# A change to a kernel

A Trainium2 kernel in raw Bass. Each change is traced through the code before it is run; then its result is given, and at the end why.

## The inputs

From the reference program:

~~~python
kernel_name = 'mk_xattn_ffn_d1_seqx_r8_77ffc2'
~~~

The reference program's inputs, by name, type and shape:

~~~text
x: float32 [64, 64, 128]
ctx_1024: float32 [64, 64, 128]
L0_xattn_igate_kernel: float32 [384, 4]
L0_xattn_igate_bias: float32 [4]
L0_xattn_fgate_kernel: float32 [384, 4]
L0_xattn_fgate_bias: float32 [4]
L0_xattn_outnorm_scale: float32 [128]
L0_ffn_Wqkv: float32 [6, 128, 3072]
L0_ffn_q_scale: float32 [6, 64]
L0_ffn_k_scale: float32 [6, 64]
L0_ffn_Wo: float32 [6, 1024, 128]
L0_ffn_ln_g: float32 [6, 128]
L0_ffn_ln_b: float32 [6, 128]
L0_ffn_W1: float32 [6, 128, 682]
L0_ffn_b1: float32 [6, 682]
L0_ffn_W2: float32 [6, 341, 128]
L0_ffn_b2: float32 [6, 128]
~~~

## The kernel

This version passes the check below. Parts that the changes do not touch are left out, as marked.

~~~python
from contextlib import ExitStack
import numpy as np
import concourse.bass as bass
from concourse import mybir
F32 = mybir.dt.float32
F32R = mybir.dt.float32r
BF16 = mybir.dt.bfloat16
I32 = mybir.dt.int32
ALU = mybir.AluOpType
ACT = mybir.ActivationFunctionType
AX_X = mybir.AxisListType.X
NSEQ, S, D = 64, 64, 128
NPAIR = NSEQ // 2
TOK = 2 * S
NTOK = NSEQ * S
NTILE = NPAIR
NQUAD = NTILE // 2
DEPTH, HEADS, DH = 6, 16, 64
INNER = HEADS * DH
XH = 4
XD = D // XH
FF = 341
FCH = [128, 128, FF - 256]
WINDOW = 32
NVEC = 9
MASKED = -1.0e30
MAGIC = float(0x5F3759DF)
WCOL = [0, INNER, 512, INNER + 512, 2 * INNER, 2 * INNER + 512]
UNITS = 8
LSTEPS, GSTEPS, ASTEPS, BSTEPS, BNORM = 8, 4, 6, 24, 16
SSTEPS = 14
def constants():
    half = np.arange(0, DH, 2, dtype=np.float64)
    inv_freq = 1.0 / 10000.0 ** (half / DH)
    t = np.arange(S, dtype=np.float64)
    freqs = np.concatenate([t[:, None] * inv_freq[None]] * 2, -1)
    base = (half + 0.4 * DH) / (1.4 * DH)
    scale = np.concatenate([base[None] ** ((t - S // 2) / (WINDOW // 2))[:, None]] * 2, -1)
    sign = np.where(np.arange(DH) < DH // 2, -1.0, 1.0)[None]
    rot = np.stack([8 * np.cos(freqs) * scale, 8 * sign * np.sin(freqs) * scale,
                    np.cos(freqs) / scale, sign * np.sin(freqs) / scale], 1)
    rot = np.tile(rot, (2, 1, 1)).astype(np.float32).reshape(TOK, 4 * DH)
    i, j = np.arange(S)[:, None], np.arange(S)[None]
    band = np.where((j <= i) & (j >= i - WINDOW), 0.0, MASKED).astype(np.float32)
    band = np.tile(band, (2, 8))
    causal = np.tile(np.where(i <= j, 0.0, MASKED).astype(np.float32), (2, 1))
    return rot, band, causal
def transformer_program(nc, x, ctx_in, wgate, bgate, outnorm, wqkv, qscale, kscale, wo, w1, w2, vec,
                        rot_c, band_c, causal_c, out):
    with ExitStack() as stack:
        def sb(name, shape, dt=F32):
            return stack.enter_context(nc.sbuf_tensor(name, shape, dt))
        def bank(name):
            return stack.enter_context(nc.psum_tensor(name, [128, 512], F32))
        def sem(name):
            return stack.enter_context(nc.semaphore(name))
        QKV = [bank("qkv0"), bank("qkv1")]
        TP = [bank("tp0"), bank("tp1")]
        SC = [bank("sc0"), bank("sc1")]
        OT = [bank("ot0"), bank("ot1")]
        SCX = [SC[0], SC[1], QKV[0], QKV[1]]
        xtok = sb("xtok", [128, NTOK])
        xT = sb("xT", [128, NTOK])
        ident = sb("ident", [128, 128])
        identb = sb("identb", [128, 128], BF16)
        cst = sb("cst", [128, 4])
        rot_base = sb("rot_base", [128, 4 * DH])
# ... lines 68 to 103 left out
        fsq = sb("fsq", [128, 256])
        fln = sb("fln", [128, 256])
        frs = sb("frs", [128, 256])
        fxn = sb("fxn", [128, 256])
        fh = sb("fh", [128, 3, 256])
        ctok = arena[:, 0:4096]
        xlT = arena[:, 4096:8192]
        wg = sb("wg", [128, 3, 8])
        wg_kv = sb("wg_kv", [128, 8])
        bg = sb("bg", [128, 8])
        onorm = sb("onorm", [128, D])
        causal = sb("causal", [128, S])
        gtok = sb("gtok", [128, NPAIR, 8])
        gpk = sb("gpk", [128, 8, 128])
        gro = sb("gro", [128, 8, 128])
        a_tok = sb("a_tok", [128, 128])
        em_tok = sb("em_tok", [128, 128])
        st_x = sb("st_x", [128, 512])
        st_c = sb("st_c", [128, 512])
        st_v = sb("st_v", [128, 16, 33])
        st_sel = sb("st_sel", [128, 16])
        st_em = sb("st_em", [128, 16])
        st_a = sb("st_a", [128, 16])
        st_xT = sb("st_xT", [128, 512])
        st_cT = sb("st_cT", [128, 512])
        gexp = sb("gexp", [128, 1024])
        hmix = sb("hmix", [128, 512])
        psq = sb("psq", [128, 512])
        psm = sb("psm", [128, 12, 16])
        ld_x, ld_ctx, ld_small = sem("ld_x"), sem("ld_ctx"), sem("ld_small")
        ld_wqkv, ld_wo, ld_ffn = sem("ld_wqkv"), sem("ld_wo"), sem("ld_ffn")
        stored = sem("stored")
        const_made, const_init = sem("const_made"), sem("const_init")
        small_ready = sem("small_ready")
        norm_step, gate_step, scan_step, first_step, second_step = map(
            sem, ("norm_step", "gate_step", "scan_step", "first_step", "second_step"))
        ctx_staged, kept, scored, staged, mixed = map(sem, ("ctx_staged", "kept", "scored", "staged", "mixed"))
        x1_mm, x1_kept = sem("x1_mm"), sem("x1_kept")
        qkv_mm, t_mm, s_mm, pt_mm, pv_mm, wo_mm = map(sem, ("qkv_mm", "t_mm", "s_mm", "pt_mm", "pv_mm", "wo_mm"))
        centre_mm, var_mm, w1_mm, w2_mm = map(sem, ("centre_mm", "var_mm", "w1_mm", "w2_mm"))
        qk_sq, qkv_evac, qkt_evac, e_exp, pt_evac, ot_evac = map(
            sem, ("qk_sq", "qkv_evac", "qkt_evac", "e_exp", "pt_evac", "ot_evac"))
        fsq_done, fln_done, frs_done, gelu_done, whi_done = map(
            sem, ("fsq_done", "fln_done", "frs_done", "gelu_done", "whi_done"))
        ss_red, newton, qn_ready, u_ready, s_max, s_sub, e_sum, e_inv = map(
            sem, ("ss_red", "newton", "qn_ready", "u_ready", "s_max", "s_sub", "e_sum", "e_inv"))
        resid, xs_half, xs_ready, fx_ready, fn_step, fxn_ready, h_ready, ffn_done = map(
            sem, ("resid", "xs_half", "xs_ready", "fx_ready", "fn_step", "fxn_ready", "h_ready", "ffn_done"))
        wlo_done, tabs_ready, vec_ready = sem("wlo_done"), sem("tabs_ready"), sem("vec_ready")
        t_done, rot_ready, pn_ready = sem("t_done"), sem("rot_ready"), sem("pn_ready")
        end_mm, end_add = sem("end_mm"), sem("end_add")
        ST = [psm[:, k, :] for k in range(12)]
        HALVES = (slice(0, 64), slice(64, 128))
        def bc(ap, n):
            return ap.unsqueeze(2).broadcast_to([ap.shape[0], ap.shape[1], n])
        def mid(ap, n):
            return ap.unsqueeze(1).broadcast_to([ap.shape[0], n, ap.shape[1]])
        def g3(ap, n):
            return ap.rearrange("p (a n) -> p a n", n=n)
        def views(k, width):
            cols = bass.ds(k * width, width) if not isinstance(k, int) else slice(k * width, k * width + width)
            return xT[0:64, cols], g3(xT[64:128, cols], S)[:, :, 0:S - 1]
        def late(t):
            return g3(t[64:128, :], S)[:, :, 1:S]
        block = stack.enter_context(nc.Block())
        @block.sync
        def _(sp):
            xv = x.rearrange("(p t) d -> t p d", t=TOK)
            cv = ctx_in.rearrange("(p t) d -> t p d", t=TOK)
            for k in range(2):
                sl = slice(k * 2048, (k + 1) * 2048)
                sp.dma_start(g3(xtok[:, sl], D), xv[:, k * 16:(k + 1) * 16, :]).then_inc(ld_x, 16)
                sp.dma_start(g3(ctok[:, sl], D), cv[:, k * 16:(k + 1) * 16, :]).then_inc(ld_ctx, 16)
            sp.dma_start(wg[:], wgate.rearrange("(k p) g -> p k g", p=128)).then_inc(ld_small, 16)
            sp.dma_start(bg[:], bgate.partition_broadcast(128)).then_inc(ld_small, 16)
# ... lines 179 to 207 left out
        def _(pool):
# ... lines 209 to 217 left out
            def rotate(n, i, first=False):
                tab = tabs[:, (i % 2) * 2 * DH:(i % 2) * 2 * DH + DH]
                pool.wait_ge(qn_ready, 4 * n + i + 1)
                if not first:
                    pool.wait_ge(t_mm, 4 * n + i - 3)
                gps.tensor_tensor(g3(tr[:, i, :], DH), g3(qn[:, i, :], DH), mid(tab, 8), ALU.mult).then_inc(t_done, 1)
                pool.wait_ge(t_done, 4 * n + i + 1)
                pool.wait_ge(u_ready, 4 * n + i + 1)
                gps.tensor_tensor(tr[:, i, :], tr[:, i, :], ur[:, i, :], ALU.add).then_inc(rot_ready, 1)
            def normalise(m, g):
                pool.wait_ge(e_inv, 2 * m + g + 1)
                gps.tensor_tensor(g3(es[:, g, :], S), g3(es[:, g, :], S), bc(sinv[:, g, :], S),
                                  ALU.mult).then_inc(pn_ready, 1)
            def step(n, a=True, b=True, first=False):
                if b:
                    normalise(n - 1, 0)
                if a:
                    rotate(n, 0, first)
                    rotate(n, 1, first)
                if b:
                    normalise(n - 1, 1)
                if a:
                    rotate(n, 2, first)
                    rotate(n, 3, first)
# ... lines 242 to 248 left out
        def _(pe):
            mm = nc.tensor.matmul
            def carry_wait(col=0):
                mm(OT[0][:, col:col + 1], identb[:], identb[:, 0:1], start=True, stop=True)
            def stage_transposes(u, first=False):
                pe.wait_ge(norm_step, LSTEPS * u + LSTEPS)
                pe.wait_ge(ctx_staged, u + 1)
                if not first:
                    pe.wait_ge(kept, u)
                for bk, src in zip(TP, (st_x, st_c)):
                    for k in range(4):
                        last = nc.tensor.transpose(bk[:, k * 128:(k + 1) * 128], src[:, k * 128:(k + 1) * 128], ident[:])
                last.then_inc(gate_step, 1)
            def gate_products(u):
                pe.wait_ge(gate_step, GSTEPS * u + 2)
                for k in range(4):
                    mm(SC[0][:, 8 * k:8 * k + 8], st_xT[:, k * 128:(k + 1) * 128], wg[:, 0, :], start=True, stop=False)
                    last = mm(SC[0][:, 8 * k:8 * k + 8], st_cT[:, k * 128:(k + 1) * 128], wg_kv[:], start=False, stop=True)
                last.then_inc(gate_step, 1)
# ... lines 268 to 274 left out
            pe.wait_ge(scan_step, 6)
            nc.tensor.transpose(TP[0][:, 0:128], gpk[:, 3, :], ident[:])
            nc.tensor.transpose(TP[0][:, 128:256], gpk[:, 0, :], ident[:]).then_inc(scan_step, 1)
            pe.wait_ge(scan_step, 12)
            nc.tensor.transpose(TP[1][:, 0:128], gro[:, 3, :], ident[:])
            nc.tensor.transpose(TP[1][:, 128:256], gro[:, 6, :], ident[:]).then_inc(scan_step, 1)
            def gate_rows_and_scores(u, first=False):
                pe.wait_ge(first_step, ASTEPS * u + 1)
                for k in range(4):
                    for h in range(XH):
                        for b in range(2):
                            c = k * XH + h
                            o = (k % 2) * 256 + h * 64
                            last = mm(TP[k // 2][HALVES[b], o:o + 64], st_sel[:, c:c + 1].broadcast_to([128, 64]),
                                      gro[:, 5, 64 * b:64 * b + 64], start=True, stop=True)
                last.then_inc(first_step, 1)
                if not first:
                    pe.wait_ge(x1_kept, u - 1)
                for k in range(4):
                    for b in range(2):
                        for h in range(XH):
                            c = k * 128 + 64 * b
                            last = mm(SCX[h][HALVES[b], k * 64:k * 64 + 64], st_cT[32 * h:32 * h + 32, c:c + 64],
                                      st_xT[32 * h:32 * h + 32, c:c + 64], start=True, stop=True,
                                      tile_position=(32 * h, 64 * b))
                last.then_inc(scored, 1)
            def mixed_values(u):
                pe.wait_ge(first_step, ASTEPS * u + ASTEPS)
                pe.wait_ge(staged, u + 1)
                carry_wait()
                for k in range(4):
                    for h in range(XH):
                        for b in range(2):
                            c = k * XH + h
                            o = (k % 2) * 132 + h * 33
                            last = mm(OT[k // 2][HALVES[b], o:o + 33], gexp[HALVES[b], c * 64:(c + 1) * 64],
                                      st_v[HALVES[b], c, :], start=True, stop=True)
                last.then_inc(second_step, 1)
            def mixed_transposes(u, last_unit=False):
                pe.wait_ge(second_step, BSTEPS * u + BSTEPS + (0 if last_unit else 1))
                if last_unit:
                    pe.wait_ge(x1_kept, u)
                for k in range(4):
                    last = nc.tensor.transpose(QKV[0][:, k * 128:(k + 1) * 128], st_x[:, k * 128:(k + 1) * 128], ident[:])
                last.then_inc(x1_mm, 1)
            gate_rows_and_scores(0, first=True)
            mixed_values(0)
            gate_rows_and_scores(1, first=True)
            with pe.Fori(1, UNITS - 1) as u:
                mixed_values(u)
                mixed_transposes(u - 1)
                gate_rows_and_scores(u + 1)
            mixed_values(UNITS - 1)
            mixed_transposes(UNITS - 2)
            mixed_transposes(UNITS - 1, last_unit=True)
            def project(n, par, i, first=False, layer=None):
                if layer is not None:
                    pe.wait_ge(whi_done, 6 * layer + i + 1)
                    pe.wait_ge(wlo_done, 6 * layer + i + 1)
                if not first or i >= 2:
                    pe.wait_ge(qkv_evac, 6 * n + i - 1)
                bk = QKV[i % 2]
                xh, xl = (t[:, par * 128:(par + 1) * 128] for t in (xs_hi, xs_lo))
                wh, wl = (t[:, WCOL[i]:WCOL[i] + 512] for t in (w_hi, w_lo))
                mm(bk[:], xh, wh, start=True, stop=False)
                mm(bk[:], xh, wl, start=False, stop=False)
                mm(bk[:], xl, wh, start=False, stop=True).then_inc(qkv_mm, 1)
            def transposes(m, i, first):
                if not first and i in (0, 3):
                    pe.wait_ge(pt_evac, 2 * m - 1 + i // 3)
                if i >= 2:
                    pe.wait_ge(qkt_evac, 4 * m + i - 1)
                pe.wait_ge(rot_ready, 4 * m + i + 1)
                for k in range(4):
                    last = nc.tensor.transpose(TP[i % 2][:, k * 128:(k + 1) * 128], tr[:, i, k * 128:(k + 1) * 128], ident[:])
                last.then_inc(t_mm, 1)
            def scores(m, g, first, up=None, down=None):
# ... lines 352 to 367 left out
            def prob_transposes(m, g, b=True):
                if g == 1 and b:
                    pe.wait_ge(qkt_evac, 4 * m + 6)
                pe.wait_ge(pn_ready, 2 * m + g + 1)
                for k in range(4):
                    last = nc.tensor.transpose(TP[g][:, k * 128:(k + 1) * 128], es[:, g, k * 128:(k + 1) * 128], ident[:])
                last.then_inc(pt_mm, 1)
            def values(m, g, par, first):
# ... lines 376 to 380 left out
                if g == 0:
                    carry_wait()
                else:
                    carry_wait(256)
                for k in range(4):
# ... lines 386 to 392 left out
            def out_product(w, L):
                pe.wait_ge(ld_wo, 16 * L + 16)
                pe.wait_ge(ot_evac, w + 1)
                for k in range(8):
                    last = mm(OT[0][:, 0:128], wo_s[:, k, :], oT[:, k, :], start=(k == 0), stop=(k == 7))
                last.then_inc(wo_mm, 1)
            def ffn_centre(f, scored):
                pe.wait_ge(s_sub, scored)
                pe.wait_ge(fx_ready, f + 1)
                mm(SC[1][:, 0:256], centring[:], fx[:], start=True, stop=True).then_inc(centre_mm, 1)
            def ffn_var(f):
                pe.wait_ge(fsq_done, f + 1)
                mm(SC[1][:, 256:512], ones[:], fsq[:], start=True, stop=True).then_inc(var_mm, 1)
            def ffn_up(f, L, t):
                pe.wait_ge(resid, t + 1)
                pe.wait_ge(ld_ffn, 32 * L + 32)
                pe.wait_ge(fxn_ready, f + 1)
                for bk, parts in ((OT[0], ((1, 0), (1, 1))), (OT[1], ((1, 2), (0, 2))), (TP[1], ((0, 0), (0, 1)))):
                    for k, (gate, c) in enumerate(parts):
                        o = gate * FF + c * 128
                        last = mm(bk[0:FCH[c], k * 256:(k + 1) * 256], w1_s[:, o:o + FCH[c]], fxn[:], start=True, stop=True)
                    last.then_inc(w1_mm, 1)
            def ffn_down(f, scored):
                pe.wait_ge(s_sub, scored)
                pe.wait_ge(h_ready, 3 * f + 3)
                for c in range(3):
                    last = mm(SC[0][:, 0:256], w2_s[0:FCH[c], c, :], fh[0:FCH[c], c, :], start=(c == 0), stop=(c == 2))
                last.then_inc(w2_mm, 1)
            def step(n, par, L, a=True, b=True, c=True, up=None, down=None, first=False, b_first=False, c_first=False,
# ... lines 422 to 464 left out
                if up is not None:
                    ffn_up(up, L if ffn_layer is None else ffn_layer, t)
            pe.wait_ge(const_made, 6)
            step(0, 0, 0, b=False, c=False, first=True, layer=0)
# ... lines 469 to 500 left out
        def _(act):
            fn = nc.scalar.activation
            EPS = cst[:, 0:1]
            ONE = cst[:, 1:2]
            act.wait_ge(const_made, 6)
            act.wait_ge(ld_ctx, 32)
            def exp_ln_tables():
                nc.scalar.preload_act_table_set("natural_log_exp_and_others")
            exp_ln_tables()
            def ln_square(step, base):
                act.wait_ge(step, base + 3)
                fn(psq[:], st_x[:], ACT.Square).then_inc(step, 1)
            def ln_rstd(step, base):
                act.wait_ge(step, base + 5)
                fn(ST[2][:, 0:4], ST[2][:, 0:4], ACT.Ln, bias=EPS, scale=1.0 / D).then_inc(step, 1)
                act.wait_ge(step, base + 6)
                fn(ST[2][:, 0:4], ST[2][:, 0:4], ACT.Exp, scale=-0.5).then_inc(step, 1)
            def to_products(u):
                act.wait_ge(gate_step, GSTEPS * u + 1)
                nc.scalar.copy(st_xT[:], TP[0][:])
                nc.scalar.copy(st_cT[:], TP[1][:]).then_inc(gate_step, 1)
            def keep(u):
                nc.scalar.copy(xlT[:, bass.ds(u * 512, 512)], TP[0][:])
                nc.scalar.copy(xT[:, bass.ds(u * 512, 512)], TP[1][:]).then_inc(kept, 1)
            nc.scalar.copy(st_c[:], ctok[:, 0:512]).then_inc(ctx_staged, 1)
            ln_square(norm_step, 0)
            ln_rstd(norm_step, 0)
            with act.Fori(0, UNITS - 1) as u:
                to_products(u)
                ln_square(norm_step, LSTEPS * u + LSTEPS)
                nc.scalar.copy(st_c[:], ctok[:, bass.ds(u * 512 + 512, 512)]).then_inc(ctx_staged, 1)
                ln_rstd(norm_step, LSTEPS * u + LSTEPS)
                keep(u)
            to_products(UNITS - 1)
            keep(UNITS - 1)
            act.wait_ge(scan_step, 3)
            fn(gpk[:, 2, :], gpk[:, 2, :], ACT.Exp).then_inc(scan_step, 1)
            act.wait_ge(scan_step, 4)
            fn(gpk[:, 2, :], gpk[:, 2, :], ACT.Ln, bias=ONE).then_inc(scan_step, 1)
            act.wait_ge(scan_step, 13)
            nc.scalar.copy(a_tok[:], TP[1][:, 0:128])
            fn(em_tok[:], TP[1][:, 128:256], ACT.Exp).then_inc(scan_step, 1)
            def first_operands(u):
                act.wait_ge(first_step, ASTEPS * u)
                nc.scalar.copy(ST[7][:, 0:1], ident[:, 0:1])
                nc.scalar.copy(st_xT[:], xlT[:, bass.ds(u * 512, 512)])
                nc.scalar.copy(st_cT[:], xT[:, bass.ds(u * 512, 512)])
                nc.scalar.copy(st_a[:], a_tok[:, bass.ds(u * 16, 16)])
                nc.scalar.copy(st_sel[:], ident[:, bass.ds(u * 16, 16)]).then_inc(first_step, 1)
            def second_operands(u):
                nc.scalar.copy(st_v[:, :, 0:XD], g3(ctok[:, bass.ds(u * 512, 512)], XD))
                nc.scalar.copy(st_em[:], em_tok[:, bass.ds(u * 16, 16)]).then_inc(staged, 1)
            def weights_exp(u):
                act.wait_ge(first_step, ASTEPS * u + 4)
                fn(gexp[:], gexp[:], ACT.Exp).then_inc(first_step, 1)
            def second_part(u, meanwhile=None):
                base = BSTEPS * u
                act.wait_ge(second_step, base + 9)
                fn(psq[:], hmix[:], ACT.Square).then_inc(second_step, 1)
                if meanwhile is not None:
                    weights_exp(meanwhile)
                act.wait_ge(second_step, base + 11)
                fn(ST[5][:], ST[5][:], ACT.Ln, bias=EPS, scale=1.0 / XD).then_inc(second_step, 1)
                act.wait_ge(second_step, base + 12)
                fn(ST[5][:], ST[5][:], ACT.Exp, scale=-0.5).then_inc(second_step, 1)
                ln_square(second_step, base + BNORM)
                ln_rstd(second_step, base + BNORM)
            def keep_x1(u):
                act.wait_ge(x1_mm, u + 1)
                nc.scalar.copy(ST[9][:, 0:1], ident[:, 0:1])
                nc.scalar.copy(xT[:, bass.ds(u * 512, 512)], QKV[0][:]).then_inc(x1_kept, 1)
            act.wait_ge(scan_step, SSTEPS)
            nc.scalar.copy(st_xT[:], xlT[:, 0:512])
            nc.scalar.copy(st_cT[:], xT[:, 0:512])
            nc.scalar.copy(st_a[:], a_tok[:, 0:16])
            nc.scalar.copy(st_sel[:], ident[:, 0:16]).then_inc(first_step, 1)
            second_operands(0)
            weights_exp(0)
            first_operands(1)
            second_part(0, meanwhile=1)
            second_operands(1)
            with act.Fori(1, UNITS - 1) as u:
                first_operands(u + 1)
                keep_x1(u - 1)
                second_part(u, meanwhile=u + 1)
                second_operands(u + 1)
            keep_x1(UNITS - 2)
            second_part(UNITS - 1)
            keep_x1(UNITS - 1)
            def split_hi(L, i, first=False):
                if i == 0:
                    act.wait_ge(ld_wqkv, 16 * L + 16)
                if not first:
                    act.wait_ge(qkv_mm, 6 * NTILE * L - 5 + i)
                sl = slice(WCOL[i], WCOL[i] + 512)
                nc.scalar.copy(w_hi[:, sl], w_raw[:, sl]).then_inc(whi_done, 1)
            def stationary_hi(n, par, local, early=False):
                if not early:
                    act.wait_ge(qkv_mm, 6 * n - 6)
                    act.wait_ge(xs_ready, n - 1)
                lo, hi = views(local, 128)
                half = slice(par * 128, par * 128 + 128)
                nc.scalar.copy(xs_hi[0:64, half], lo)
                nc.scalar.copy(late(xs_hi[:, half]), hi).then_inc(xs_half, 1)
            def ffn_input(f, q):
                act.wait_ge(resid, 2 * f + 2)
                lo, hi = views(q, 256)
                nc.scalar.copy(fx[0:64, :], lo)
                nc.scalar.copy(late(fx), hi).then_inc(fx_ready, 1)
            def square_qk(n, i, first):
                act.wait_ge(qkv_mm, 6 * n + i + 1)
                if not first or i >= 2:
                    act.wait_ge(ss_red, 4 * n + i - 1)
                fn(sq[:, i % 2, :], QKV[i % 2][:], ACT.Square).then_inc(qk_sq, 1)
            def evacuate_qk(n, i, first):
                if not first:
                    act.wait_ge(qn_ready, 4 * n + i - 3)
                nc.scalar.copy(raw[:, i, :], QKV[i % 2][:]).then_inc(qkv_evac, 1)
            def evacuate_v(n, i, par, early):
                act.wait_ge(qkv_mm, 6 * n + i + 1)
                if not early and i == 4:
                    act.wait_ge(pv_mm, 2 * n - 2)
                nc.scalar.copy(vt[:, par, (i - 4) * 512:(i - 3) * 512], QKV[i % 2][:]).then_inc(qkv_evac, 1)
            def evacuate_t(m, i, first):
                act.wait_ge(t_mm, 4 * m + i + 1)
                if not first:
                    act.wait_ge(s_mm, 2 * m - 1 + i // 2)
                dst = (qT, kT)[i % 2]
                nc.scalar.copy(dst[:, i // 2, :, :].rearrange("p k n -> p (k n)"), TP[i % 2][:]).then_inc(qkt_evac, 1)
            def exponent(m, g):
                act.wait_ge(s_sub, 2 * m + g + 1)
                fn(es[:, g, :], es[:, g, :], ACT.Exp).then_inc(e_exp, 1)
            def evacuate_pt(m, g, first):
                act.wait_ge(pt_mm, 2 * m + g + 1)
                if not first:
                    act.wait_ge(pv_mm, 2 * m - 1 + g)
                nc.scalar.copy(pT[:, g, :, :].rearrange("p k n -> p (k n)"), TP[g][:]).then_inc(pt_evac, 1)
            def evacuate_ot(m, first):
                act.wait_ge(pv_mm, 2 * m + 2)
                if not first:
                    act.wait_ge(wo_mm, m)
                for s in range(2):
                    last = nc.scalar.copy(oT[:, :, s * 64:s * 64 + 64], g3(OT[s][:], 64))
                last.then_inc(ot_evac, 1)
            def ffn_square(f):
                act.wait_ge(centre_mm, f + 1)
                fn(fsq[:], SC[1][:, 0:256], ACT.Square).then_inc(fsq_done, 1)
            def ffn_rstd(f):
                act.wait_ge(var_mm, f + 1)
                fn(fln[:], SC[1][:, 256:512], ACT.Ln, bias=EPS).then_inc(fln_done, 1)
                act.wait_ge(fln_done, f + 1)
                fn(frs[:], fln[:], ACT.Exp, scale=-0.5).then_inc(frs_done, 1)
            def ffn_gelu(f, L):
                act.wait_ge(vec_ready, L + 1)
                for c in range(3):
                    if c != 1:
                        act.wait_ge(w1_mm, 3 * f + 1 + c // 2)
                    src = OT[0][:, c * 256:(c + 1) * 256] if c < 2 else OT[1][0:FCH[2], 0:256]
                    fn(fh[0:FCH[c], c, :], src, ACT.Gelu, bias=vecs[0:FCH[c], 6 + c:7 + c]).then_inc(gelu_done, 1)
            def step(n, par, L, a=True, b=True, c=True, up=None, first=False, b_first=False, c_first=False,
                     early=False, split=None, nxt=None, up_q=None):
                m, t = n - 1, n - 2
                def hi(*chunks):
                    if split is not None:
                        for i in chunks:
                            split_hi(split, i, first)
# ... lines 667 to 716 left out
            act.wait_ge(small_ready, 1)
            act.wait_ge(x1_kept, UNITS)
            stationary_hi(0, 0, 0, early=True)
            step(0, 0, 0, b=False, c=False, first=True, early=True, split=0, nxt=1)
# ... lines 721 to 744 left out
        def _(dve):
            v = nc.vector
            tt, ts, stt = v.tensor_tensor, v.tensor_scalar, v.scalar_tensor_tensor
            v.memset(xs_hi[:].bitcast(F32), 0.0)
            v.memset(xs_lo[:].bitcast(F32), 0.0)
# ... lines 750 to 754 left out
            v.tensor_copy(identb[:], ident[:])
            tt(centring[:], ident[:], ones[:], ALU.subtract)
            v.tensor_copy(vecs[:], vecs_all[:, 0:NVEC]).then_inc(vec_ready, 1)
            tt(tabs[:], rot_base[:], scales[:, 0, :, :].rearrange("p a b -> p (a b)"), ALU.mult).then_inc(tabs_ready, 1)
            tt(wg_kv[:], wg[:, 1, :], wg[:, 2, :], ALU.add).then_inc(small_ready, 1)
            def ln_sums(step, base, xs, free=None):
                if base is not None:
                    dve.wait_ge(step, base)
                    v.memset(ST[8][:, 0:1], 0.0)
                else:
                    base = 0
                v.tensor_reduce(ST[0][:, 0:4], g3(xs, D), AX_X, ALU.add).then_inc(step, 1)
                dve.wait_ge(step, base + 1)
                ts(ST[1][:, 0:4], ST[0][:, 0:4], 1.0 / D, None, ALU.mult).then_inc(step, 1)
                dve.wait_ge(step, base + 2)
                if free is not None:
                    dve.wait_ge(*free)
                    v.memset(ST[8][:, 0:1], 0.0)
                tt(g3(st_x[:], D), g3(xs, D), bc(ST[1][:, 0:4], D), ALU.subtract).then_inc(step, 1)
                dve.wait_ge(step, base + 4)
                v.tensor_reduce(ST[2][:, 0:4], g3(psq[:], D), AX_X, ALU.add).then_inc(step, 1)
            def ln_scale(step, base):
                dve.wait_ge(step, base + 7)
                tt(g3(st_x[:], D), g3(st_x[:], D), bc(ST[2][:, 0:4], D), ALU.mult).then_inc(step, 1)
            def keep_gates(u):
                dve.wait_ge(gate_step, GSTEPS * u + 3)
                ts(gtok[:, bass.ds(u * 4, 4), :], g3(SC[0][:, 0:32], 8), 1.0, None, ALU.mult).then_inc(gate_step, 1)
            dve.wait_ge(ld_x, 32)
            ln_sums(norm_step, None, xtok[:, 0:512])
            ln_scale(norm_step, 0)
            with dve.Fori(0, UNITS - 1) as u:
                ln_sums(norm_step, LSTEPS * u + LSTEPS, xtok[:, bass.ds(u * 512 + 512, 512)], free=(gate_step, GSTEPS * u + 1))
                ln_scale(norm_step, LSTEPS * u + LSTEPS)
                keep_gates(u)
            keep_gates(UNITS - 1)
            dve.wait_ge(gate_step, UNITS * GSTEPS)
            tt(g3(gpk[:, 0, :], XH), gtok[:, :, 0:4], mid(bg[:, 0:4], NPAIR), ALU.add)
            tt(g3(gpk[:, 1, :], XH), gtok[:, :, 4:8], mid(bg[:, 4:8], NPAIR), ALU.add).then_inc(scan_step, 1)
            dve.wait_ge(scan_step, 1)
            ts(gpk[:, 2, :], gpk[:, 1, :], -1.0, None, ALU.mult).then_inc(scan_step, 1)
            dve.wait_ge(scan_step, 2)
            tt(gpk[:, 2, :], gpk[:, 2, :], gpk[:, 1, :], ALU.min).then_inc(scan_step, 1)
            dve.wait_ge(scan_step, 5)
            stt(gpk[:, 3, :], gpk[:, 1, :], 0.0, gpk[:, 2, :], ALU.min, ALU.subtract).then_inc(scan_step, 1)
            dve.wait_ge(scan_step, 7)
            v.tensor_copy(gro[:, 0:2, :], g3(TP[0][:, 0:256], 128)).then_inc(scan_step, 1)
            dve.wait_ge(scan_step, 8)
            for sl in HALVES:
                last = v.tensor_tensor_scan(gro[:, 2, sl], gro[:, 0, sl], gro[:, 7, sl], 0.0, ALU.add, ALU.add)
            last.then_inc(scan_step, 1)
            dve.wait_ge(scan_step, 9)
            tt(gro[:, 3, :], gro[:, 1, :], gro[:, 2, :], ALU.subtract).then_inc(scan_step, 1)
            dve.wait_ge(scan_step, 10)
            for sl in HALVES:
                last = v.tensor_tensor_scan(gro[:, 4, sl], gro[:, 3, sl], gro[:, 7, sl], -3.0e38, ALU.max, ALU.add)
            last.then_inc(scan_step, 1)
            dve.wait_ge(scan_step, 11)
            ts(gro[:, 5, :], gro[:, 4, :], -1.0, None, ALU.mult)
            stt(gro[:, 6, :], gro[:, 2, :], -1.0, gro[:, 4, :], ALU.mult, ALU.subtract).then_inc(scan_step, 1)
            def log_weights(u):
                base = ASTEPS * u
                dve.wait_ge(first_step, base + 2)
                for k in range(2):
                    last = tt(g3(gexp[:, k * 512:(k + 1) * 512], S), g3(TP[k][:], S), bc(st_a[:, k * 8:(k + 1) * 8], S), ALU.add)
                last.then_inc(first_step, 1)
                dve.wait_ge(first_step, base + 3)
                stt(g3(gexp[:], S), g3(gexp[:], S), 0.0, mid(causal[:], 16), ALU.min, ALU.add).then_inc(first_step, 1)
            def weighted_scores(u):
                dve.wait_ge(first_step, ASTEPS * u + 5)
                dve.wait_ge(scored, u + 1)
                for h in range(XH):
                    e = gexp[:].rearrange("p (k h s) -> p k h s", k=4, h=XH)[:, :, h, :]
                    last = stt(e, g3(SCX[h][:, 0:256], S), float(XD) ** -0.5, e, ALU.mult, ALU.mult)
                last.then_inc(first_step, 1)
            def second_part(u, following=None, first=False):
                base = BSTEPS * u
                dve.wait_ge(second_step, base + 1)
                for k in range(2):
                    last = ts(ST[3][:, k * 8:(k + 1) * 8], g3(OT[k][:, 0:264], 33)[:, :, 32], -1.0, None, ALU.mult)
                last.then_inc(second_step, 1)
                dve.wait_ge(second_step, base + 2)
                for k in range(2):
                    last = tt(ST[3][:, k * 8:(k + 1) * 8], g3(OT[k][:, 0:264], 33)[:, :, 32], ST[3][:, k * 8:(k + 1) * 8], ALU.max)
                last.then_inc(second_step, 1)
                dve.wait_ge(second_step, base + 3)
                tt(ST[3], ST[3], st_em[:], ALU.max).then_inc(second_step, 1)
                dve.wait_ge(second_step, base + 4)
                ts(ST[3], ST[3], 1e-6, None, ALU.add).then_inc(second_step, 1)
                dve.wait_ge(second_step, base + 5)
                v.reciprocal(ST[3], ST[3]).then_inc(second_step, 1)
                dve.wait_ge(second_step, base + 6)
                for k in range(2):
                    last = tt(g3(hmix[:, k * 256:(k + 1) * 256], XD), g3(OT[k][:, 0:264], 33)[:, :, 0:32],
                              bc(ST[3][:, k * 8:(k + 1) * 8], XD), ALU.mult)
                last.then_inc(second_step, 1)
                dve.wait_ge(second_step, base + 7)
                v.tensor_reduce(ST[4], g3(hmix[:], XD), AX_X, ALU.add).then_inc(second_step, 1)
                dve.wait_ge(second_step, base + 8)
                ts(ST[4], ST[4], 1.0 / XD, None, ALU.mult).then_inc(mixed, 1)
                dve.wait_ge(mixed, u + 1)
                tt(g3(hmix[:], XD), g3(hmix[:], XD), bc(ST[4], XD), ALU.subtract).then_inc(second_step, 1)
                if following is not None:
                    log_weights(following)
                dve.wait_ge(second_step, base + 10)
                v.tensor_reduce(ST[5], g3(psq[:], XD), AX_X, ALU.add).then_inc(second_step, 1)
                dve.wait_ge(second_step, base + 13)
                tt(g3(hmix[:], XD), g3(hmix[:], XD), bc(ST[5], XD), ALU.mult).then_inc(second_step, 1)
                dve.wait_ge(second_step, base + 14)
                tt(g3(hmix[:], D), g3(hmix[:], D), mid(onorm[:], 4), ALU.mult).then_inc(second_step, 1)
                x1 = xtok[:, bass.ds(u * 512, 512)]
                dve.wait_ge(second_step, base + 15)
                tt(x1, x1, hmix[:], ALU.add).then_inc(second_step, 1)
                if following is not None:
                    weighted_scores(following)
                ln_sums(second_step, base + BNORM, x1, free=None if first else (x1_mm, u))
                ln_scale(second_step, base + BNORM)
            log_weights(0)
            weighted_scores(0)
            second_part(0, following=1, first=True)
            with dve.Fori(1, UNITS - 1) as u:
                second_part(u, following=u + 1)
            second_part(UNITS - 1)
            def split_lo(L, *chunks):
                for i in chunks:
                    dve.wait_ge(whi_done, 6 * L + i + 1)
                    sl = slice(WCOL[i], WCOL[i] + 512)
                    tt(w_lo[:, sl], w_raw[:, sl], w_hi[:, sl].bitcast(F32), ALU.subtract).then_inc(wlo_done, 1)
            def stationary_lo(n, par, local):
                dve.wait_ge(xs_half, n + 1)
                lo, hi = views(local, 128)
                half = slice(par * 128, par * 128 + 128)
                tt(xs_lo[0:64, half], lo, xs_hi[0:64, half].bitcast(F32), ALU.subtract)
                tt(late(xs_lo[:, half]), hi, late(xs_hi[:, half].bitcast(F32)), ALU.subtract).then_inc(xs_ready, 1)
            def sum_squares(n, i, first):
                dve.wait_ge(qk_sq, 4 * n + i + 1)
                if i == 0 and not first:
                    dve.wait_ge(newton, 12 * n)
                v.tensor_reduce(ss[:, 8 * i:8 * i + 8], g3(sq[:, i % 2, :], DH), AX_X, ALU.add).then_inc(ss_red, 1)
            def norm_op(n, k, first):
                y, a, b = nwt[:, 0, :], nwt[:, 1, :], nwt[:, 2, :]
                if k == 0:
                    dve.wait_ge(ss_red, 4 * n + 4)
                    op = ts(ss[:], ss[:], 1e-24, None, ALU.max)
                else:
                    dve.wait_ge(newton, 12 * n + k)
                    if k == 1:
                        op = ts(seed[:], ss[:].bitcast(I32), 1, None, ALU.logical_shift_right)
                    elif k == 2:
                        op = ts(y.bitcast(I32), seed[:], -1.0, MAGIC, ALU.mult, ALU.add)
                    elif k % 3 == 0:
                        op = tt(a, y, y, ALU.mult)
                    elif k % 3 == 1:
                        op = stt(b, a, -0.5, ss[:], ALU.mult, ALU.mult)
                    else:
                        op = stt(rinv[:] if k == 11 else y, b, 1.5, y, ALU.add, ALU.mult)
                op.then_inc(newton, 1)
            def unit_qk(n, i, first):
                if i == 0:
                    dve.wait_ge(newton, 12 * n + 12)
                    dve.wait_ge(qkv_evac, 6 * n + 4)
                if i == 0 and not first:
                    dve.wait_ge(t_done, 4 * n)
                tt(g3(qn[:, i, :], DH), g3(raw[:, i, :], DH), bc(rinv[:, 8 * i:8 * i + 8], DH), ALU.mult).then_inc(qn_ready, 1)
            def sine_qk(n, i, first):
                dve.wait_ge(qn_ready, 4 * n + i + 1)
                if i == 0 and not first:
                    dve.wait_ge(rot_ready, 4 * n)
                o = (2 * (i % 2) + 1) * DH
                swapped = qn[:, i, :].rearrange("p (h t d) -> p h t d", t=2, d=32)[:, :, ::-1, :]
                tab = tabs[:, o:o + DH].rearrange("p (t d) -> p t d", t=2).unsqueeze(1).broadcast_to([128, 8, 2, 32])
                tt(ur[:, i, :].rearrange("p (h t d) -> p h t d", t=2, d=32), swapped, tab, ALU.mult).then_inc(u_ready, 1)
            def row_max(m, g):
                dve.wait_ge(s_mm, 2 * m + g + 1)
                v.tensor_reduce(smax[:, g, :], g3(SC[g][:], S), AX_X, ALU.max).then_inc(s_max, 1)
            def row_shift(m, g, first):
                dve.wait_ge(s_max, 2 * m + g + 1)
                if not first:
                    dve.wait_ge(pt_mm, 2 * m + g - 1)
                tt(g3(es[:, g, :], S), g3(SC[g][:], S), bc(smax[:, g, :], S), ALU.subtract).then_inc(s_sub, 1)
            def row_sum(m, g):
                dve.wait_ge(e_exp, 2 * m + g + 1)
                v.tensor_reduce(ssum[:, g, :], g3(es[:, g, :], S), AX_X, ALU.add).then_inc(e_sum, 1)
            def row_inverse(m, g, first):
                dve.wait_ge(e_sum, 2 * m + g + 1)
                if not first:
                    dve.wait_ge(pn_ready, 2 * m + g - 1)
                v.reciprocal(sinv[:, g, :], ssum[:, g, :]).then_inc(e_inv, 1)
            def residual(w, local):
                dve.wait_ge(wo_mm, w + 1)
                cols = bass.ds(local * 128, 128) if not isinstance(local, int) else slice(local * 128, local * 128 + 128)
                tt(xT[:, cols], OT[0][:, 0:128], xT[:, cols], ALU.add).then_inc(resid, 1)
            def ffn_scale(f):
                dve.wait_ge(frs_done, f + 1)
                tt(fxn[:], SC[1][:, 0:256], frs[:], ALU.mult).then_inc(fn_step, 1)
            def ffn_gain(f):
                dve.wait_ge(fn_step, f + 1)
                ts(fxn[:], fxn[:], vecs[:, 0:1], vecs[:, 1:2], ALU.mult, ALU.add).then_inc(fxn_ready, 1)
            def ffn_hidden(f):
                for c in (0, 1, 2):
                    dve.wait_ge(gelu_done, 3 * f + c + 1)
                    if c == 0:
                        dve.wait_ge(w1_mm, 3 * f + 3)
                    rows = slice(0, FCH[c])
                    src = TP[1][rows, c * 256:(c + 1) * 256] if c < 2 else OT[1][rows, 256:512]
                    stt(fh[rows, c, :], src, vecs[rows, 3 + c:4 + c], fh[rows, c, :], ALU.add, ALU.mult).then_inc(h_ready, 1)
            def ffn_residual(f, q):
                dve.wait_ge(w2_mm, f + 1)
                cols = bass.ds(q * 256, 256) if not isinstance(q, int) else slice(q * 256, q * 256 + 256)
                stt(xT[:, cols], SC[0][:, 0:256], vecs[:, 2:3], xT[:, cols], ALU.add, ALU.add).then_inc(ffn_done, 1)
            def new_tables(L, n):
                dve.wait_ge(t_done, 4 * n)
                tt(tabs[:], rot_base[:], scales[:, bass.ds(L, 1), :, :].rearrange("p o a b -> p (o a b)"),
                   ALU.mult).then_inc(tabs_ready, 1)
                dve.wait_ge(tabs_ready, L + 1)
            def step(n, par, a=True, b=True, w=None, up=None, down=None, down_q=None, nxt=None, first=False, b_first=False,
                     tables=None):
                m = n - 1
                def norm_ops(*ops):
                    if a:
                        for k in ops:
                            norm_op(n, k, first)
# ... lines 976 to 1036 left out
                if a:
                    sine_qk(n, 2, first)
                    sine_qk(n, 3, first)
            dve.wait_ge(x1_kept, UNITS)
            dve.wait_ge(tabs_ready, 1)
            stationary_lo(0, 0, 0)
# ... lines 1043 to 1049 left out
            with dve.Fori(1, DEPTH) as L:
# ... lines 1051 to 1055 left out
                dve.wait_ge(ffn_done, g)
                ts(vecs[:], vecs_all[:, bass.ds(L * NVEC, NVEC)], 1.0, None, ALU.mult).then_inc(vec_ready, 1)
                with dve.Fori(2, NQUAD) as q:
                    n, g = NTILE * L + 2 * q, NQUAD * L + q
# ... lines 1060 to 1068 left out
            for k in range(UNITS):
                dve.wait_ge(end_mm, k + 1)
                sl = slice(k * 512, (k + 1) * 512)
                tt(xtok[:, sl], QKV[k % 2][:], xtok[:, sl], ALU.add).then_inc(end_add, 1)
_ARRAYS = ["x", "ctx", "wgate", "bgate", "outnorm", "wqkv", "qscale", "kscale", "wo", "w1", "w2", "vec", "rot", "band", "causal"]
def kernel(**inputs):
# ... lines 1075 to 1100 left out
    for name in _ARRAYS:
        arr = _np.ascontiguousarray(a[name])
        arrays[f"in_{name}"] = arr
        args.append(nc.dram_tensor(f"in_{name}", arr.shape, _mybir.dt.from_np(arr.dtype), kind="ExternalInput").ap())
    args.append(nc.dram_tensor("out_x", (NTOK, D), _mybir.dt.float32, kind="ExternalOutput").ap())
# ... lines 1106 to 1109 left out
~~~

## The check

Each version is built for the chip and then run in the instruction-level simulator with its race detector on. The run must end, and the outputs must be finite and agree with the reference within bounds. A version can fail by a data race, a semaphore race, a deadlock, NaN or inf, wrong values, a read of memory that it has not written, or a refusal by the build. The simulator fills memory that was never written with NaN and refuses most reads of bytes that still belong to an earlier tile.

## Change 1, to the kernel above

~~~diff
--- before.py
+++ after.py
@@ -563,6 +563,8 @@
                 fn(ST[5][:], ST[5][:], ACT.Ln, bias=EPS, scale=1.0 / XD).then_inc(second_step, 1)
                 act.wait_ge(second_step, base + 12)
                 fn(ST[5][:], ST[5][:], ACT.Exp, scale=-0.5).then_inc(second_step, 1)
+                if meanwhile is not None:
+                    second_operands(meanwhile)
                 ln_square(second_step, base + BNORM)
                 ln_rstd(second_step, base + BNORM)
             def keep_x1(u):
@@ -578,12 +580,10 @@
             weights_exp(0)
             first_operands(1)
             second_part(0, meanwhile=1)
-            second_operands(1)
             with act.Fori(1, UNITS - 1) as u:
                 first_operands(u + 1)
                 keep_x1(u - 1)
                 second_part(u, meanwhile=u + 1)
-                second_operands(u + 1)
             keep_x1(UNITS - 2)
             second_part(UNITS - 1)
             keep_x1(UNITS - 1)
~~~

### Trace

1. The diff, hunk by hunk.
   - Hunk 1: ACT's `second_part` gains `second_operands(meanwhile)` between the `Exp` on `ST[5]` and `ln_square`. It touches `st_v`, `st_em`, `ctok`, `em_tok` and `staged`.
   - Hunk 2: the calls `second_operands(1)` and, in the loop, `second_operands(u + 1)` after `second_part` are removed. Shapes and indices stay the same.

2. Is every unit still staged once? The first `second_operands(0)` gives `staged` 1. `second_part(0, meanwhile=1)` gives 2. The loop u=1..6 stages units 2..7, giving 3..8. `second_part(UNITS - 1)` has no `meanwhile`. PE waits `staged, u + 1`, at most 8. The counts agree, so nothing starves.

3. Can the early write of `st_em` hit a pending read? DVE reads it in `tt(ST[3], ST[3], st_em[:], ALU.max)`, whose increment makes base+4. The new call sits behind `act.wait_ge(second_step, base + 12)`. The chain +4, +5, ... +9 (DVE), +10 (ACT), +11 (DVE), +12 (ACT) runs through that read. If the counts mean what they say, the read is finished.

4. Can the early write of `st_v` hit PE's matmuls? `mixed_values(u)` reads `st_v[HALVES[b], c, :]` and its last matmul makes base+1. The Trainium skill's TensorE page says matmuls complete in program order, so that increment covers all 32. The base+12 wait is later. Sources `ctok` and `em_tok` were made before the scan ended and have no writer here. Operands are the same ACT copies in SBUF, so legality does not change.

5. What does `staged` release? PE's `mixed_values(u + 1)` has two waits: `first_step, ASTEPS * (u+1) + ASTEPS` and `staged, u + 2`. It then does `last.then_inc(second_step, 1)`. That is a second source of increments on the counter that DVE and ACT step through.

6. Before the change, for u=0: ACT staged unit 1 after `ln_rstd(second_step, 16)`, whose `Exp` makes count 23. Only DVE's `ln_scale` increment (24) was then outstanding. No wait asks for 24 alone: `second_part(1)` waits 25, and `mixed_transposes(0)` waits 24+1=25. PE's increment could therefore land beside DVE's without harm.

7. After the change, u=0: ACT issues the `Exp` making 13, then the two copies, then `staged` becomes 2. DVE continues: wait 13, makes 14; wait 14, makes 15; wait 15, makes 16 with the `x1` addition. Then `weighted_scores(1)` waits `first_step` 11 and `scored` 2 and makes `first_step` 12. PE's waits for `mixed_values(1)` are 12 and `staged` 2, both now met.

8. Does another wait hold PE until count 24? In `mixed_values` only `carry_wait()` and the matmuls follow; `carry_wait` is a plain matmul with no semaphore wait. Before it PE runs `gate_rows_and_scores(1, first=True)`, which does not wait on `second_step`. Nothing holds it.

9. What is in flight meanwhile? DVE `ln_sums(second_step, 16, x1)`: wait 16, reduce makes 17; wait 17, `ts` makes 18; wait 18, subtraction makes 19. ACT waits 19, `Square` makes 20. DVE waits 20, reduce makes 21. ACT waits 21, `Ln` makes 22; waits 22, `Exp` makes 23. DVE waits 23, scale makes 24. PE's extra increment may arrive anywhere in this run.

10. Example: count is 20 when `psq` is squared and PE has added one, so it reads 21. ACT's `wait_ge(step, base + 5)`, which is 21, can pass before DVE's reduction into `ST[2]`. Likewise `wait 19` can be met by 18 plus PE's increment, before `st_x` is centred. The same wait is met by different increments according to timing.

11. Middle trip u=3: base is 72. PE's increment for unit 4 was meant as 97 but is unordered with 89..96. DVE's `free=(x1_mm, u)` wait comes after wait 90 and needs `mixed_transposes(2)`, which follows `mixed_values(3)`, not `mixed_values(4)`; it gives no order. Last trip u=6 stages unit 7 with the same exposure. `second_part(7)` has no successor and is safe.

12. Does this hang? The totals still reach 24 per unit plus one, so every threshold is reached. `OT` is read by the `hmix` product at +7, before staging, so PE's overwrite has no pending reader. The exposed accesses are those guarded by miscounted waits.

13. Weighing: PE's early `second_step` increment is unordered with waits 17..23 in every unit but the last, on every schedule. Stale `ST[2]`, `psq` or `st_x` reads, or wrong values, are consequences that need particular timing. The forecast is a semaphore race on `second_step`, with a data race as the runner-up.

Verdict before the run: it fails with a semaphore race (chance of passing: 4 in 100).

### Result

The version failed with a semaphore race.

~~~text
SemaphoreRace: PE (I-589) increments semaphore 114:second_step from 21 to 22 and is not ordered after DVE (I-4798)'s wait for it >= 17, which can be met by DVE (I-4796) (incremented it to 17) and also by this update: on hardware the wait may pass after either.
~~~

## Trying a fix

Step 13 found it: the message's `second_step` wait >= 17 is unit 0's `ln_sums` wait in DVE, and PE's 21-to-22 increment ends `mixed_values(1)`. PE must wait for `BSTEPS * u` before `mixed_values(u)`; this keeps ACT's early copies and covers loop and tail.

~~~diff
--- before.py
+++ after.py
@@ -322,7 +322,9 @@
             gate_rows_and_scores(1, first=True)
             with pe.Fori(1, UNITS - 1) as u:
+                pe.wait_ge(second_step, BSTEPS * u)
                 mixed_values(u)
                 mixed_transposes(u - 1)
                 gate_rows_and_scores(u + 1)
+            pe.wait_ge(second_step, BSTEPS * (UNITS - 1))
             mixed_values(UNITS - 1)
             mixed_transposes(UNITS - 2)
~~~

PE's increment to 24u+1 now follows all 24 increments of the previous unit, so no earlier threshold can count it. A deadlock is the new risk, but that unit's `weighted_scores` and its `x1_mm` wait need only `gate_rows_and_scores` and `mixed_transposes` calls that PE issues before the new wait. No count changes. The early `st_v` and `st_em` writes still follow their readers through base+12, so a pass is very likely. Chance of passing: 93 in 100.

The patched version passed the check.

The pass confirms that PE's increment is now ordered and that no deadlock follows in the simulator; the patched version was not run on a chip. The patch cures the fault but adds more order than the data need: it gives up overlapping the next unit's value matmuls with this unit's norm. The copies stay early. Waiting just before the incrementing matmul would hold back less. Neither wait was tested alone.

## Why change 1 failed

The deciding rule is the message's: a wait must not be meetable by an increment that it does not count and that is ordered neither after the wait nor after the increments it counted. Before the change, `second_operands` stood after `ln_rstd`, so only DVE's last increment could be missing, and in units 0 to 6 no wait asks for that count alone.

Results on a chip could be wrong (not run): the exposed DVE wait guards `ts(ST[1]...)` reading `ST[0]`, and the Trainium skill's VectorE page measures on trn2 that, with no semaphore between two consecutive VectorE ops, the second can read stale the last columns that the first wrote.

The trace in hindsight. The forecast was right. Step 7 decided it, with steps 8 and 9. Step 5 says "a second source of increments"; DVE and ACT both already increment `second_step`, so PE is the third engine. Step 12 says "24 per unit plus one"; the plus one holds for units 0 to 6, while unit 7 ends at 192, which is 24 times 8, because no later unit adds to it. The other counts agree on recount. The result settles that in the simulated run the increment really lands inside the stretch that step 9 lists. The stale reads of step 10 were not reported. The data race named as runner-up was not reported either; it would be a consequence of the same miscounted waits, which the patched version puts in order.

To carry over. When staging for the next unit is moved earlier, list every increment that the staging semaphore releases, and check whether any lands on a counter that the current unit is still stepping through; for each of those waits, such an increment that the wait does not count must be ordered after the wait or after the increments that the wait counts.
